# A change to a kernel

A Trainium2 kernel in Tile. Each change is traced through the code before it is run; then its result is given, and at the end why.

## The inputs

The reference program's inputs, by name, type and shape:

~~~text
x: float32 [8, 112, 512]
ctx_2048: float32 [8, 375, 512]
L0_attn_W_Q: float32 [16, 128, 512]
L0_attn_W_K: float32 [16, 128, 512]
L0_attn_W_V: float32 [16, 128, 512]
L0_attn_W_O: float32 [16, 512, 128]
L0_xattn_Wq: float32 [512, 512]
L0_xattn_Wg: float32 [512, 512]
L0_xattn_bg: float32 [512]
L0_xattn_Wkv: float32 [1024, 512]
L0_xattn_Wo: float32 [512, 512]
L0_ffn_router_weight: float32 [8, 512]
L0_ffn_router_bias: float32 [8]
L0_ffn_gate_up_proj: float32 [8, 512, 1024]
L0_ffn_gate_up_proj_bias: float32 [8, 1024]
L0_ffn_down_proj: float32 [8, 512, 512]
L0_ffn_down_proj_bias: float32 [8, 512]
~~~

## The kernel

This version passes the check below. Parts that the changes do not touch are left out, as marked.

~~~python
import itertools
import math
from contextlib import ExitStack
import concourse.bass as bass
import concourse.tile as tile
from concourse import mybir
from concourse._compat import with_exitstack
from concourse.masks import make_block_diagonal, make_identity
F32 = mybir.dt.float32
AF = mybir.ActivationFunctionType
I32 = mybir.dt.int32
U32 = mybir.dt.uint32
ALU = mybir.AluOpType
AX = mybir.AxisListType
ET = mybir.EngineType
ORDERED = {ET.PE, ET.DVE, ET.Activation, ET.SP}
P = 128
B, S, D = 8, 112, 512
T = B * S
NT = T // P
HALF = T // 2
C = D // P
NH, DH = 16, 128
G = 4
SC, NSC = 125, 3
XH = 32
E, I = 8, 512
W = 516
XF, XD, XS, XK = 512, 513, 514, 515
NB = T // P
NQ = 4
LISTS = ((5, 3), (6, 2), (NT, 16))
STEPS = 21
LN_EPS = 1e-5
X_EPS = 1e-6
ALPHA, LIMIT = 1.702, 7.0
@with_exitstack
def decoder_layer(ctx: ExitStack, tc: tile.TileContext, t_in: dict, out: bass.AP):
    nc = tc.nc
    const = ctx.enter_context(tc.tile_pool(name="const", bufs=1))
    keep = ctx.enter_context(tc.tile_pool(name="keep", bufs=1))
    wts = ctx.enter_context(tc.tile_pool(name="wts", bufs=1))
    small = ctx.enter_context(tc.tile_pool(name="small", bufs=4))
    dram = ctx.enter_context(
        tc.tile_pool(name="dram", bufs=1, space=bass.MemoryType.DRAM)
    )
    psum = ctx.enter_context(
        tc.tile_pool(name="psum", bufs=4, space=bass.MemoryType.PSUM)
    )
    def bank(name: str, tag: str = "mm"):
        return psum.tile([P, 512], F32, tag=tag, name=name)
    slab = [wts.tile([P, C, 512], F32, name=f"slab{i}") for i in range(9)]
    drawn = itertools.cycle(range(8))
    def weights(which: str, i: int, at=None):
        w = slab[next(drawn) if at is None else at]
        nc.sync.dma_start(out=w.rearrange("p c n -> p (c n)"), in_=t_in[which][i])
        return w
    xe = keep.tile([P, NT, W], F32, tag="xn", name="xn")
    xn = xe[:, :, :D]
    for t in range(NT):
        nc.scalar.dma_start(out=xn[:, t, :], in_=t_in["x"][t * P : (t + 1) * P, :])
    ident = const.tile([P, P], F32, name="ident")
    make_identity(nc, ident)
    bdmask = const.tile([P, P], F32, name="bdmask")
    make_block_diagonal(nc, bdmask, XH)
    ones = const.tile([P, 1], F32, name="ones")
    nc.vector.memset(ones, 1.0)
    eps = const.tile([P, 1], F32, name="eps")
    nc.vector.memset(eps, LN_EPS)
    def counting(name: str, shape, pattern):
        c = const.tile(shape, F32, name=name)
        nc.gpsimd.iota(
            c,
            pattern=pattern,
            base=0,
            channel_multiplier=0,
            allow_small_or_imprecise_dtypes=True,
        )
        return c
    before = const.tile([P, P], F32, name="before")
    nc.gpsimd.memset(before, 1.0)
    nc.gpsimd.affine_select(
        out=before,
        in_=before,
# ... lines 85 to 90 left out
    allones = const.tile([P, P], F32, name="allones")
# ... lines 92 to 113 left out
    store = dram.tile([(E * NB + 1) * P, W], F32, name="store")
    total = dram.tile([T + P, D], F32, name="total")
# ... lines 116 to 123 left out
    )
    flat = slab[8].rearrange("p c n -> p (c n)")
    gub, gubT = flat[:, 640 : 640 + 16 * C], flat[: 16 * C, 768 : 768 + P]
    nc.scalar.dma_start(out=gub, in_=t_in["gub"])
    gubs = dram.tile([E, 2 * I], F32, name="gubs")
    def turn_biases():
        ps = bank("gubps", "aux")
        nc.tensor.transpose(ps[: 16 * C, :P], gub, ident)
        nc.scalar.copy(gubT, ps[: 16 * C, :P])
        nc.scalar.dma_start(
            out=gubs.rearrange("e (r p) -> (e r) p", p=P), in_=gubT
        )
    def clear(n: int):
        if n < E:
            part = store[n * T : (n + 1) * T, :].rearrange("(b p) w -> p b w", p=P)
            nc.sync.dma_start(
                out=part, in_=blank.unsqueeze(1).broadcast_to([P, NB, W])
            )
        else:
            nc.sync.dma_start(out=store[E * T :, :], in_=blank)
            nc.sync.dma_start(
                out=total.rearrange("(b p) w -> p b w", p=P),
                in_=blank[:, :D].unsqueeze(1).broadcast_to([P, NT + 1, D]),
            )
    def transposed(name: str):
        xT = keep.tile([P, C, T], F32, tag="xT", name=name)
        for t in range(NT):
            ps = bank(f"{name}_ps{t}")
            for c in range(C):
                nc.tensor.transpose(
                    ps[:, c * P : (c + 1) * P], xn[:, t, c * P : (c + 1) * P], ident
                )
            src = ps.rearrange("p (c n) -> p c n", c=C)
            if t % 2:
                nc.scalar.copy(xT[:, :, t * P : (t + 1) * P], src)
            else:
                nc.vector.tensor_copy(xT[:, :, t * P : (t + 1) * P], src)
        return xT
    def layernorm(t: int, name: str):
        st = small.tile([P, 6], F32, tag="st", name=f"st_{name}_{t}")
        nc.vector.bn_stats(st, xn[:, t, :])
        mv = small.tile([P, 2], F32, tag="mv", name=f"mv_{name}_{t}")
        nc.vector.bn_aggr(mv, st)
        sd = small.tile([P, 1], F32, tag="sd", name=f"sd_{name}_{t}")
        nc.scalar.activation(sd, mv[:, 1:2], AF.Sqrt, bias=eps)
        rstd = small.tile([P, 1], F32, tag="rstd", name=f"rstd_{name}_{t}")
        nc.vector.reciprocal(rstd, sd)
        nc.vector.tensor_scalar(
            xn[:, t, :], xn[:, t, :], mv[:, 0:1], rstd, ALU.subtract, ALU.mult
        )
    def feature_map(dst, ps, tmp):
        nc.vector.tensor_scalar_min(tmp, ps, 0.0)
        nc.scalar.activation(tmp, tmp, AF.Exp)
        nc.vector.scalar_tensor_tensor(dst, ps, 0.0, tmp, ALU.max, ALU.add)
    def project_and_add(aT, w, tag: str, tiles=range(NT)):
        for t in tiles:
            ps = bank(f"{tag}_{t}")
            for c in range(C):
                nc.tensor.matmul(
                    ps,
                    aT[:, c, t * P : (t + 1) * P],
                    w[:, c, :],
                    start=(c == 0),
                    stop=(c == C - 1),
                )
            nc.vector.tensor_add(xn[:, t, :], xn[:, t, :], ps)
            yield t
    xT = transposed("x0T")
    turn_biases()
    with tc.tile_pool(name="att", bufs=2) as att:
        def project_v(g: int):
            w = weights("wv", g)
            v = att.tile([S, B, 512], F32, tag="v", name=f"v_{g}")
            for b in range(B):
                ps = bank(f"vps_{g}_{b}")
                for c in range(C):
                    nc.tensor.matmul(
                        ps[:S, :],
                        xT[:, c, b * S : (b + 1) * S],
                        w[:, c, :],
                        start=(c == 0),
                        stop=(c == C - 1),
                    )
                if b % 2:
                    nc.scalar.copy(v[:, b, :], ps[:S, :])
                else:
                    nc.vector.tensor_copy(v[:, b, :], ps[:S, :])
            return v
        def patterns(h: int, wq, wk):
            hl = h % G
            qk = {}
            for half in range(2):
                for n, w in (("q", wq), ("k", wk)):
                    if half == 0:
                        qk[n] = att.tile([P, T], F32, tag=n, name=f"{n}_{h}")
                    ps = bank(f"{n}ps_{h}_{half}")
                    cols = slice(half * HALF, (half + 1) * HALF)
                    for c in range(C):
                        nc.tensor.matmul(
                            ps[:, :HALF],
                            w[:, c, hl * DH : (hl + 1) * DH],
                            xT[:, c, cols],
                            start=(c == 0),
                            stop=(c == C - 1),
                        )
                    if n == "q":
                        nc.scalar.copy(qk[n][:, cols], ps[:, :HALF])
                    else:
                        nc.vector.tensor_copy(qk[n][:, cols], ps[:, :HALF])
            pats = []
            for half in range(2):
                ps = bank(f"sps_{h}_{half}", "aux")
                for i in range(4):
                    rows = slice((half * 4 + i) * S, (half * 4 + i + 1) * S)
                    nc.tensor.matmul(
                        ps[:S, i * S : (i + 1) * S],
                        qk["q"][:, rows],
                        qk["k"][:, rows],
                        start=True,
                        stop=True,
                    )
                p = att.tile([S, 4, S], F32, tag="p", name=f"p_{h}_{half}", bufs=5)
                nc.scalar.activation(
                    p.rearrange("s b m -> s (b m)"),
                    ps[:S, :HALF],
                    AF.Copy,
                    scale=1.0 / math.sqrt(DH),
                )
                nc.gpsimd.affine_select(
                    out=p,
                    in_=p,
                    pattern=[[0, 4], [-1, S]],
                    compare_op=ALU.is_ge,
                    fill=-1e9,
                    base=0,
                    channel_multiplier=1,
                )
                nm = small.tile([S, 4], F32, tag="nm", name=f"nm_{h}_{half}")
                nc.vector.tensor_reduce(nm, p, AX.X, ALU.max, negate=True)
                nc.vector.tensor_add(p, p, nm.unsqueeze(2).broadcast_to([S, 4, S]))
                nc.scalar.activation(p, p, AF.Exp)
                rs = small.tile([S, 4], F32, tag="rs", name=f"rs_{h}_{half}")
                nc.vector.tensor_reduce(rs, p, AX.X, ALU.add)
                nc.vector.reciprocal(rs, rs)
                nc.vector.tensor_mul(p, p, rs.unsqueeze(2).broadcast_to([S, 4, S]))
                pats.append(p)
            return pats
        def mix(h: int, pats, v, zT):
            hl = h % G
            for half, p in enumerate(pats):
# ... lines 274 to 278 left out
                pT = att.tile([S, HALF], F32, tag="pT", name=f"pT_{h}_{half}")
                nc.scalar.copy(pT, pps[:S, :HALF])
                zps = bank(f"zps_{h}_{half}", "aux")
                for i in range(4):
                    nc.tensor.matmul(
                        zps[:, i * S : (i + 1) * S],
                        v[:, half * 4 + i, hl * DH : (hl + 1) * DH],
# ... lines 286 to 291 left out
                )
        behind = None
        v = wq = wk = wo = zT = None
        for h in range(NH + 1):
            if h < NH:
                g = h // G
                if h % G == 0:
                    v = project_v(g)
                    wq, wk = weights("wq", g), weights("wk", g)
                    wo = weights("wo", g)
                if 2 <= h < E + 3:
                    clear(h - 2)
                pats = patterns(h, wq, wk)
            if behind is not None:
                hb, pats_b, v_b, wo_b = behind
                if hb % G == 0:
                    zT = keep.tile(
                        [P, G, T], F32, tag="big", name=f"zT_{hb}", bufs=2
                    )
                mix(hb, pats_b, v_b, zT)
# ... lines 312 to 317 left out
    rw = const.tile([P, C, E], F32, name="rw")
    nc.scalar.dma_start(out=rw.rearrange("p c e -> p (c e)"), in_=t_in["rw"])
    rb = const.tile([P, E], F32, name="rb")
    nc.scalar.dma_start(out=rb, in_=t_in["rb"].partition_broadcast(P))
    db = const.tile([E, D], F32, name="db")
    nc.scalar.dma_start(out=db, in_=t_in["db"])
    sT = const.tile([E, T], F32, name="sT")
    rows = const.tile([P, NT, 2], I32, name="rows")
    def route(t: int):
        x2T = side.tile([P, C, P], F32, tag="x2T", name=f"x2T_{t}")
        ps = bank(f"x2T_ps{t}", "aux")
# ... lines 329 to 339 left out
        def piece(name: str, n: int, dtype=F32):
            return small.tile([P, n], dtype, tag=name, name=f"{name}_{t}")
# ... lines 342 to 349 left out
        first, both = piece("first", E), piece("both", E)
# ... lines 351 to 369 left out
        nc.vector.tensor_sub(rows[:, t, 1:2], w2[:, 1:2], w2[:, 0:1])
        d = piece("d", 1)
        nc.vector.tensor_sub(d, m8[:, 1:2], m8[:, 0:1])
        ex = piece("ex", 2)
        nc.scalar.activation(ex[:, 1:2], d, AF.Exp)
        nc.vector.tensor_scalar_add(ex[:, 0:1], ex[:, 1:2], 1.0)
# ... lines 376 to 379 left out
        for k in range(2):
            put = nc.gpsimd.indirect_dma_start(
                out=store,
                out_offset=bass.IndirectOffsetOnAxis(ap=rows[:, t, k : k + 1], axis=0),
                in_=xe[:, t, :],
                in_offset=None,
            )
            if t + k:
                tc.declare_no_dep(put.ins, group="puts", reason="rows differ")
            tc.add_to_no_dep_group("puts", put.ins)
        sco = piece("sco", E)
        nc.vector.tensor_scalar_mul(sco, both, xe[:, t, XS : XS + 1])
        nc.vector.scalar_tensor_tensor(
            sco, first, xe[:, t, XD : XD + 1], sco, ALU.mult, ALU.add
        )
        yield
        sps = bank(f"sTps_{t}", "aux")
        nc.tensor.matmul(sps[:E, :P], sco, ident, start=True, stop=True)
        nc.scalar.copy(sT[:, t * P : (t + 1) * P], sps[:E, :P])
    es = const.tile([P, STEPS], F32, name="es")
    eb = const.tile([P, 3, STEPS], I32, name="eb")
    taken = const.tile([P, len(LISTS) + 1, E + 1], F32, name="taken")
    nc.vector.memset(taken, 0.0)
    def list_blocks(i: int):
        t, n = LISTS[i]
        last = i == len(LISTS) - 1
        steps = slice(sum(m for _, m in LISTS[:i]), sum(m for _, m in LISTS[: i + 1]))
        had = taken[:, i, :]
        def each(name: str):
            return const.tile([P, E], F32, name=f"{name}_{i}")
        def summed(out, e_last):
            nc.vector.tensor_reduce(out, e_last, AX.X, ALU.add)
        def per_step(e_row):
            return e_row.unsqueeze(1).broadcast_to([P, n, E])
        count, left, upto_e, jump = each("count"), each("left"), each("upto_e"), each("jump")
        nc.vector.tensor_sub(count, upto[:, t, :], upto[:, 0, :])
        cmp = const.tile([P, E, NB], F32, name=f"cmp_{i}")
        nc.vector.tensor_tensor(
            cmp,
            count.unsqueeze(2).broadcast_to([P, E, NB]),
            blocks7,
            ALU.is_gt if last else ALU.is_ge,
        )
        summed(left, cmp if last else cmp[:, :, 1:])
        nc.vector.tensor_sub(left, left, had[:, :E])
        nc.vector.tensor_tensor_scan(
            upto_e, allones[:, :E], left, 0.0, ALU.mult, ALU.add
        )
        past = const.tile([P, n, E], F32, name=f"past_{i}")
        nc.vector.tensor_tensor(past, per_step(upto_e), place[i], ALU.is_le)
        nc.vector.tensor_sub(jump, had[:, 1:], had[:, :E])
        nc.vector.tensor_sub(jump, jump, left)
        nc.vector.tensor_scalar_add(jump, jump, float(NB))
        summed(es[:, steps], past)
        nc.vector.tensor_scalar_min(es[:, steps], es[:, steps], float(E - 1))
        nc.vector.tensor_copy(eb[:, 0, steps], es[:, steps])
        nc.vector.tensor_mul(past, past, per_step(jump))
        blk = const.tile([P, n], F32, name=f"blk_{i}")
        summed(blk, past)
        nc.vector.tensor_add(blk, blk, place[i][:, :, 0])
        nc.vector.tensor_scalar(
            eb[:, 1, steps], blk, had[:, 0:1], float(E * NB), ALU.add, ALU.min
        )
        if last:
            el = es[:, steps]
            nc.vector.tensor_tensor(
                eb[:, 2, steps.start + NQ :], el[:, NQ:], el[:, :-NQ], ALU.not_equal
            )
        else:
            got = each("got")
            nc.vector.tensor_sub(got, upto_e, left)
            nc.vector.tensor_scalar(got, got, -1.0, float(n), ALU.mult, ALU.add)
            nc.vector.tensor_scalar_max(got, got, 0.0)
            nc.vector.tensor_tensor(got, got, left, ALU.min)
            nc.vector.tensor_add(taken[:, i + 1, :E], got, had[:, :E])
    side = ctx.enter_context(tc.tile_pool(name="side", bufs=1))
    xblk = [side.tile([P, W], F32, name=f"xblk{i}") for i in range(NQ + 1)]
    chains = []
    def tick():
        for chain in list(chains):
            if next(chain, "done") == "done":
                chains.remove(chain)
    def settle(n: int):
        while len(chains) > n:
            tick()
    with tc.tile_pool(name="cross", bufs=2) as cr:
        wkv = [weights("wkv", 0, 6), weights("wkv", 1, 7)]
        bg = const.tile([P, C], F32, name="bg")
        nc.sync.dma_start(out=bg, in_=t_in["bg"])
        kv = {}
        def load_context(b: int):
            cT = cr.tile([P, C, SC * NSC], F32, tag="cT", name=f"cT_{b}")
            nc.sync.dma_start(
                out=cT, in_=t_in["ctxT"][b].rearrange("(c p) s -> p c s", p=P)
            )
            kf = cr.tile([SC, NSC, 512], F32, tag="kf", name=f"kf_{b}")
            vs = cr.tile([SC, NSC, 512], F32, tag="vs", name=f"vs_{b}")
            kv[b] = (cT, kf, vs)
        def project_context(b: int, sc: int, n: int):
            cT, kf, vs = kv[b]
            ps = bank(f"kvps_{b}_{sc}_{n}")
            for c in range(C):
                nc.tensor.matmul(
                    ps[:SC, :],
                    cT[:, c, sc * SC : (sc + 1) * SC],
                    wkv[n][:, c, :],
                    start=(c == 0),
                    stop=(c == C - 1),
                )
            if n == 0:
                tmp = cr.tile([SC, 512], F32, tag="tmp", name=f"kt_{b}_{sc}")
                nc.vector.tensor_scalar_min(tmp, ps[:SC, :], 0.0)
                nc.scalar.activation(tmp, tmp, AF.Exp)
                kv[b, sc] = ps, tmp
            else:
                nc.scalar.copy(vs[:, sc, :], ps[:SC, :])
                ps, tmp = kv[b, sc]
                nc.vector.scalar_tensor_tensor(
                    kf[:, sc, :], ps[:SC, :], 0.0, tmp, ALU.max, ALU.add
                )
        def summarize(b: int):
            _, kf, vs = kv[b]
            kvps = bank(f"sumps_{b}", "aux")
            for g in range(C):
                cols = slice(g * P, (g + 1) * P)
                for sc in range(NSC):
                    nc.tensor.matmul(
                        kvps[:, cols],
                        kf[:, sc, cols],
                        vs[:, sc, cols],
                        start=(sc == 0),
                        stop=(sc == NSC - 1),
                    )
            ksps = bank(f"ksps_{b}", "aux")
            for g in range(C):
                for sc in range(NSC):
                    nc.tensor.matmul(
                        ksps[:, g : g + 1],
                        kf[:, sc, g * P : (g + 1) * P],
                        ones[:SC, :],
                        start=(sc == 0),
                        stop=(sc == NSC - 1),
                    )
            mask = bdmask.unsqueeze(1).broadcast_to([P, C, P])
            bdkv = cr.tile([P, C, P], F32, tag="bdkv", name=f"bdkv_{b}")
            nc.vector.tensor_mul(bdkv, mask, kvps.rearrange("p (g e) -> p g e", g=C))
            bdks = cr.tile([P, C, P], F32, tag="bdks", name=f"bdks_{b}")
            nc.vector.tensor_mul(
                bdks, mask, ksps[:, :C].unsqueeze(2).broadcast_to([P, C, P])
            )
            return bdkv, bdks
        def attend(b: int, bdkv, bdks, qf, gate):
            rows = slice(b * S, (b + 1) * S)
            dps = bank(f"dps_{b}", "aux")
            nps = bank(f"nps_{b}", "aux")
            for ps, w in ((dps, bdks), (nps, bdkv)):
                for g in range(C):
                    nc.tensor.matmul(
                        ps[:, g * S : (g + 1) * S],
                        w[:, g, :],
                        qf[:, g, rows],
                        start=True,
                        stop=True,
                    )
            z = cr.tile([P, C, S], F32, tag="z", name=f"z_{b}")
            zf = z.rearrange("p g s -> p (g s)")
            nc.vector.tensor_scalar_add(zf, dps[:, : C * S], X_EPS)
            nc.vector.reciprocal(zf, zf)
            nc.vector.tensor_mul(zf, zf, nps[:, : C * S])
            nc.vector.tensor_mul(gate[:, :, rows], gate[:, :, rows], z)
        load_context(0)
        for sc in range(NSC):
            for n in range(2):
                project_context(0, sc, n)
        wxq, wxg = weights("wxq", 0, 4), weights("wxg", 0, 5)
        wxo = weights("wxo", 0, 8)
        xT = transposed("x1T")
        qf = keep.tile([P, C, T], F32, tag="big", name="qf", bufs=2)
        gate = keep.tile([P, C, T], F32, tag="big", name="gate", bufs=2)
        for n, w in (("xq", wxq), ("xg", wxg)):
            for g in range(C):
                for half in range(2):
                    cols = slice(half * HALF, (half + 1) * HALF)
                    ps = bank(f"{n}ps_{g}_{half}")
                    for c in range(C):
                        nc.tensor.matmul(
                            ps[:, :HALF],
                            w[:, c, g * P : (g + 1) * P],
                            xT[:, c, cols],
                            start=(c == 0),
                            stop=(c == C - 1),
                        )
                    if n == "xq":
                        tmp = cr.tile([P, HALF], F32, tag="tmp", name=f"qt_{g}_{half}")
                        feature_map(qf[:, g, cols], ps[:, :HALF], tmp)
                    else:
                        nc.scalar.activation(
                            gate[:, g, cols], ps[:, :HALF], AF.Sigmoid, bias=bg[:, g : g + 1]
                        )
        biases = keep.tile([P, NQ, 2 * I], F32, tag="xT", name="biases")
        blocks = store.rearrange("(n p) w -> n p w", p=P)
        inside = "clamped where it is computed"
        def fetch_weights(s: int):
            q = s % NQ
            e = nc.values_load(
                eb[0:1, 0, s : s + 1],
                engines=[mybir.EngineType.SP],
                min_val=0,
                max_val=E - 1,
                skip_runtime_bounds_check_because=inside,
            )
            cond = None
            if s >= STEPS - late + NQ:
                cond = nc.values_load(
                    eb[0:1, 2, s : s + 1],
                    engines=[mybir.EngineType.SP],
                    min_val=0,
                    max_val=1,
                    skip_runtime_bounds_check_because=inside,
                )
            ws = slab[3 * q : 3 * q + 3]
            for w, n in zip(ws, ("wg", "wu", "wd")):
                nc.sync.dma_start(
                    out=w.rearrange("p c n -> p (c n)"),
                    in_=t_in[n][bass.ds(e, 1)].rearrange("o p n -> (o p) n"),
                    cond=cond,
                )
            nc.sync.dma_start(
                out=biases[:, q, :],
                in_=gubs[bass.ds(e, 1), :].broadcast_to([P, 2 * I]),
                cond=cond,
            )
            return (*ws, biases[:, q, :])
        def fetch_tokens(s: int):
            n = nc.values_load(
                eb[0:1, 1, s : s + 1],
                engines=[mybir.EngineType.Pool],
                min_val=0,
                max_val=E * NB,
                skip_runtime_bounds_check_because=inside,
            )
            xb = xblk[s % len(xblk)]
            nc.gpsimd.dma_start(
                out=xb, in_=blocks[bass.ds(n, 1)].rearrange("o p w -> (o p) w")
            )
            return xb
        def close(t: int):
            for _ in project_and_add(gate, wxo, "xops", (t,)):
                layernorm(t, "ln2")
            yield
            yield
            yield from route(t)
            if t == LISTS[0][0] - 1:
                yield
                list_blocks(0)
                ahead_w.extend(fetch_weights(s) for s in range(2))
                ahead_x.extend(fetch_tokens(s) for s in range(LISTS[0][1]))
            elif t == LISTS[1][0] - 1:
                yield
                list_blocks(1)
                ahead_x.extend(fetch_tokens(s) for s in range(LISTS[0][1], NQ + 1))
            elif t == NT - 1:
                yield
                list_blocks(2)
        load_context(1)
        ahead_w, ahead_x = [], []
        in_order = ctx.enter_context(tc.manual_schedule(engines=ORDERED))
        for b in range(B):
            more = b + 1 < B
            if more:
                project_context(b + 1, 0, 0)
                tick()
            sums = summarize(b)
            tick()
            if more:
                project_context(b + 1, 0, 1)
                tick()
            attend(b, *sums, qf, gate)
            tick()
            if more:
                project_context(b + 1, 1, 0)
                tick()
            if 0 < b < B - 1:
                chains.append(close(b - 1))
                tick()
            if more:
                for sc, n in ((1, 1), (2, 0), (2, 1)):
                    project_context(b + 1, sc, n)
                    tick()
            if b + 2 < B:
                load_context(b + 2)
    with tc.tile_pool(name="moe", bufs=2, reuse_waits="tile") as moe:
        for tag in ("bT", "aT"):
            for i in range(2):
                moe.tile([P, C, P], F32, tag=tag, name=f"{tag}_{-1 - i}")
        slab.extend(
            moe.tile([P, C, 512], F32, name=f"slab{i}", bufs=1) for i in range(9, 12)
        )
        def transposed_block(name: str, src):
            ps = bank(f"{name}_ps", "aux")
            for c in range(C):
                nc.tensor.transpose(
                    ps[:, c * P : (c + 1) * P], src[:, c * P : (c + 1) * P], ident
                )
            out = moe.tile([P, C, P], F32, tag=name[:2], name=name)
            nc.scalar.copy(out.rearrange("p c n -> p (c n)"), ps)
            return out
        def start(s: int):
            xb, (wg, wu, wd, bias) = ahead_x.pop(0), ahead_w.pop(0)
            st = {"w": (wg, wu), "wd": wd, "bias": bias}
            st["bT"] = transposed_block(f"bT_{s}", xb)
            st["num"] = small.tile([P, 1], I32, tag="num", name=f"num_{s}")
            nc.vector.tensor_copy(st["num"], xb[:, XK : XK + 1])
            st["score"] = small.tile([P, 1], F32, tag="score", name=f"score_{s}")
            nc.vector.scalar_tensor_tensor(
                st["score"],
                xb[:, XF : XF + 1],
                es[:, s : s + 1],
                xb[:, XD : XD + 1],
                ALU.is_equal,
                ALU.mult,
            )
            nc.vector.tensor_add(st["score"], st["score"], xb[:, XS : XS + 1])
            st["key"] = xb[:, XK : XK + 1]
            return st
        def project(s: int, st, k: int):
            ps = bank(f"gups_{s}_{k}")
            for c in range(C):
                nc.tensor.matmul(
                    ps,
                    st["bT"][:, c, :],
                    st["w"][k][:, c, :],
                    start=(c == 0),
                    stop=(c == C - 1),
                )
            a = moe.tile([P, I], F32, tag=f"gu{k}", name=f"gu_{s}_{k}")
            nc.vector.tensor_add(a, ps, st["bias"][:, k * I : (k + 1) * I])
            if k == 0:
                nc.vector.tensor_scalar_min(a, a, LIMIT)
                sg = moe.tile([P, I], F32, tag="sg", name=f"sg_{s}")
                nc.scalar.activation(sg, a, AF.Sigmoid, scale=ALPHA)
                st["g"], st["sg"] = a, sg
            else:
                nc.vector.tensor_scalar(a, a, LIMIT, -LIMIT, ALU.min, ALU.max)
                nc.vector.tensor_mul(st["g"], st["g"], st["sg"])
                nc.vector.scalar_tensor_tensor(
                    st["g"], a, 1.0, st["g"], ALU.add, ALU.mult
                )
        def down(s: int, st):
            ps = bank(f"yps_{s}", "aux")
            for c in range(C):
                nc.tensor.matmul(
                    ps,
                    st["aT"][:, c, :],
                    st["wd"][:, c, :],
                    start=(c == 0),
                    stop=(c == C - 1),
                )
            if s == STEPS - 1:
                finish(ps, st)
                return
            y = moe.tile([P, D], F32, tag="y", name=f"y_{s}")
            nc.vector.tensor_scalar_mul(y, ps, st["score"])
            nc.gpsimd.indirect_dma_start(
                out=total,
                out_offset=bass.IndirectOffsetOnAxis(ap=st["num"], axis=0),
                in_=y,
                in_offset=None,
                compute_op=ALU.add,
            )
        def finish(ps, st):
            tail = keep.tile([P, C, T], F32, tag="big", name="tail", bufs=2)
# ... lines 752 to 760 left out
            y = moe.tile([P, D], F32, tag="y", name="y_last")
            nc.scalar.copy(y, ps)
            nc.vector.tensor_scalar(
                own, token, st["key"], st["score"], ALU.is_equal, ALU.mult
            )
            for t in range(NT):
                cols = slice(t * P, (t + 1) * P)
                tot = tots[:, t % 3 * D : (t % 3 + 1) * D]
                nc.sync.dma_start(out=tot, in_=total[cols, :])
                nc.gpsimd.tensor_add(xn[:, t, :], xn[:, t, :], tot)
                ps = bank(f"fin_{t}")
                nc.tensor.matmul(ps, sT[:, cols], db, start=True, stop=False)
                nc.tensor.matmul(ps, own[:, cols], y, start=False, stop=True)
                nc.vector.tensor_add(xn[:, t, :], xn[:, t, :], ps)
                layernorm(t, "ln3")
                nc.sync.dma_start(out=out[cols, :], in_=xn[:, t, :])
        chains.append(close(NT - 1))
        steps = [start(0)]
        tick()
        ahead_w += [fetch_weights(s) for s in range(2, NQ)]
        for s in range(STEPS + 1):
            st = steps[s] if s < STEPS else None
            before_ = steps[s - 1] if s else None
            if st:
                project(s, st, 0)
                tick()
            if before_:
                before_["aT"] = transposed_block(f"aT_{s - 1}", before_["g"])
            if s + 1 < STEPS:
                steps.append(start(s + 1))
                if s == 2:
                    settle(0)
                if s >= 2 and s + 3 < STEPS:
                    ahead_x.append(fetch_tokens(s + 3))
            if st:
                project(s, st, 1)
                tick()
            if before_:
                down(s - 1, before_)
                tick()
                if s - 1 + NQ < STEPS:
                    ahead_w.append(fetch_weights(s - 1 + NQ))
def _blocks(a):
    n = a.shape[0]
    return a.reshape(n, C, P, 512).transpose(0, 2, 1, 3).reshape(n, P, C * 512)
def _laid_out(i):
    def columns(a):
        return a.reshape(D, -1, 512).transpose(1, 0, 2)
    w_q, w_k, w_v = (
        i[f"L0_attn_W_{n}"].reshape(NH * DH, D).transpose(1, 0) for n in "QKV"
    )
    gu, gub = i["L0_ffn_gate_up_proj"], i["L0_ffn_gate_up_proj_bias"]
    return {
        "x": i["x"].reshape(T, D),
        "ctxT": i["ctx_2048"].transpose(0, 2, 1),
        "wq": _blocks(columns(w_q)),
        "wk": _blocks(columns(w_k)),
        "wv": _blocks(columns(w_v)),
        "wo": _blocks(i["L0_attn_W_O"].transpose(0, 2, 1).reshape(NH // G, G * DH, D)),
        "wkv": _blocks(columns(i["L0_xattn_Wkv"].transpose(1, 0))),
# ... lines 821 to 832 left out
def kernel(**inputs):
# ... lines 834 to 838 left out
    for name, a in _laid_out({k: _np.asarray(v) for k, v in inputs.items()}).items():
        a = _np.ascontiguousarray(a)
        arrays[f"in_{name}_dram"] = a
        args[name] = nc.dram_tensor(
            f"in_{name}_dram", a.shape, mybir.dt.from_np(a.dtype), kind="ExternalInput"
        ).ap()
    out = nc.dram_tensor("out_dram", (T, D), F32, kind="ExternalOutput").ap()
# ... lines 846 to 850 left out
~~~

## The check

Each version is built for the chip and then run in the instruction-level simulator with its race detector on. The run must end, and the outputs must be finite and agree with the reference within bounds. A version can fail by a data race, a semaphore race, a deadlock, NaN or inf, wrong values, a read of memory that it has not written, or a refusal by the build. The simulator fills memory that was never written with NaN and refuses most reads of bytes that still belong to an earlier tile. Tile gives a tile its slot at its first write; tiles of one tag take their slots in the order in which the code first writes them, while other ready work may be reordered; a deadlock over slots is found when the kernel is built.

## Change 1, to the kernel above

~~~diff
--- before.py
+++ after.py
@@ -57,14 +57,16 @@
         return w
     xe = keep.tile([P, NT, W], F32, tag="xn", name="xn")
     xn = xe[:, :, :D]
-    for t in range(NT):
-        nc.scalar.dma_start(out=xn[:, t, :], in_=t_in["x"][t * P : (t + 1) * P, :])
+    wv0 = slab[next(drawn)]
+    nc.scalar.dma_start(out=xn[:, 0, :], in_=t_in["x"][:P, :])
+    for c in range(C):
+        nc.sync.dma_start(out=wv0[:, c, :], in_=t_in["wv"][0][:, c * 512 : (c + 1) * 512])
+    for t in range(1, NT):
+        nc.sync.dma_start(out=xn[:, t, :], in_=t_in["x"][t * P : (t + 1) * P, :])
     ident = const.tile([P, P], F32, name="ident")
     make_identity(nc, ident)
     bdmask = const.tile([P, P], F32, name="bdmask")
     make_block_diagonal(nc, bdmask, XH)
-    ones = const.tile([P, 1], F32, name="ones")
-    nc.vector.memset(ones, 1.0)
     eps = const.tile([P, 1], F32, name="eps")
     nc.vector.memset(eps, LN_EPS)
     def counting(name: str, shape, pattern):
@@ -145,8 +147,7 @@
                 out=total.rearrange("(b p) w -> p b w", p=P),
                 in_=blank[:, :D].unsqueeze(1).broadcast_to([P, NT + 1, D]),
             )
-    def transposed(name: str):
-        xT = keep.tile([P, C, T], F32, tag="xT", name=name)
+    def transposing(xT, name: str):
         for t in range(NT):
             ps = bank(f"{name}_ps{t}")
             for c in range(C):
@@ -158,7 +159,7 @@
                 nc.scalar.copy(xT[:, :, t * P : (t + 1) * P], src)
             else:
                 nc.vector.tensor_copy(xT[:, :, t * P : (t + 1) * P], src)
-        return xT
+            yield t
     def layernorm(t: int, name: str):
         st = small.tile([P, 6], F32, tag="st", name=f"st_{name}_{t}")
         nc.vector.bn_stats(st, xn[:, t, :])
@@ -188,13 +189,16 @@
                 )
             nc.vector.tensor_add(xn[:, t, :], xn[:, t, :], ps)
             yield t
-    xT = transposed("x0T")
-    turn_biases()
+    xT = keep.tile([P, C, T], F32, tag="xT", name="x0T")
+    turned = transposing(xT, "x0T")
     with tc.tile_pool(name="att", bufs=2) as att:
         def project_v(g: int):
-            w = weights("wv", g)
+            w = weights("wv", g) if g else wv0
             v = att.tile([S, B, 512], F32, tag="v", name=f"v_{g}")
             for b in range(B):
+                next(turned, None)
+                if b == 1:
+                    next(turned, None)
                 ps = bank(f"vps_{g}_{b}")
                 for c in range(C):
                     nc.tensor.matmul(
@@ -299,6 +303,8 @@
                     v = project_v(g)
                     wq, wk = weights("wq", g), weights("wk", g)
                     wo = weights("wo", g)
+                if h == 1:
+                    turn_biases()
                 if 2 <= h < E + 3:
                     clear(h - 2)
                 pats = patterns(h, wq, wk)
@@ -387,11 +393,15 @@
             if t + k:
                 tc.declare_no_dep(put.ins, group="puts", reason="rows differ")
             tc.add_to_no_dep_group("puts", put.ins)
-        sco = piece("sco", E)
+        return first, both
+    def keep_scores(t: int, first, both):
+        sco = small.tile([P, E], F32, tag="sco", name=f"sco_{t}")
+        yield
         nc.vector.tensor_scalar_mul(sco, both, xe[:, t, XS : XS + 1])
         nc.vector.scalar_tensor_tensor(
             sco, first, xe[:, t, XD : XD + 1], sco, ALU.mult, ALU.add
         )
+        yield
         yield
         sps = bank(f"sTps_{t}", "aux")
         nc.tensor.matmul(sps[:E, :P], sco, ident, start=True, stop=True)
@@ -453,12 +463,13 @@
             nc.vector.tensor_tensor(got, got, left, ALU.min)
             nc.vector.tensor_add(taken[:, i + 1, :E], got, had[:, :E])
     side = ctx.enter_context(tc.tile_pool(name="side", bufs=1))
-    xblk = [side.tile([P, W], F32, name=f"xblk{i}") for i in range(NQ + 1)]
-    chains = []
+    xblk = [side.tile([P, W], F32, name=f"xblk{i}") for i in range(NQ)]
+    chains, later = [], []
     def tick():
-        for chain in list(chains):
-            if next(chain, "done") == "done":
-                chains.remove(chain)
+        for several in (later, chains):
+            for chain in list(several):
+                if next(chain, "done") == "done":
+                    several.remove(chain)
     def settle(n: int):
         while len(chains) > n:
             tick()
@@ -467,13 +478,18 @@
         bg = const.tile([P, C], F32, name="bg")
         nc.sync.dma_start(out=bg, in_=t_in["bg"])
         kv = {}
+        values = [
+            cr.tile([SC, NSC, C, P + 1], F32, name=f"values{i}", bufs=1) for i in range(2)
+        ]
+        for v in values:
+            nc.gpsimd.memset(v[:, :, :, P:], 1.0)
         def load_context(b: int):
             cT = cr.tile([P, C, SC * NSC], F32, tag="cT", name=f"cT_{b}")
             nc.sync.dma_start(
                 out=cT, in_=t_in["ctxT"][b].rearrange("(c p) s -> p c s", p=P)
             )
             kf = cr.tile([SC, NSC, 512], F32, tag="kf", name=f"kf_{b}")
-            vs = cr.tile([SC, NSC, 512], F32, tag="vs", name=f"vs_{b}")
+            vs = values[b % 2]
             kv[b] = (cT, kf, vs)
         def project_context(b: int, sc: int, n: int):
             cT, kf, vs = kv[b]
@@ -492,41 +508,36 @@
                 nc.scalar.activation(tmp, tmp, AF.Exp)
                 kv[b, sc] = ps, tmp
             else:
-                nc.scalar.copy(vs[:, sc, :], ps[:SC, :])
+                nc.scalar.copy(
+                    vs[:, sc, :, :P], ps[:SC, :].rearrange("p (g e) -> p g e", g=C)
+                )
                 ps, tmp = kv[b, sc]
                 nc.vector.scalar_tensor_tensor(
                     kf[:, sc, :], ps[:SC, :], 0.0, tmp, ALU.max, ALU.add
                 )
         def summarize(b: int):
             _, kf, vs = kv[b]
-            kvps = bank(f"sumps_{b}", "aux")
-            for g in range(C):
-                cols = slice(g * P, (g + 1) * P)
-                for sc in range(NSC):
-                    nc.tensor.matmul(
-                        kvps[:, cols],
-                        kf[:, sc, cols],
-                        vs[:, sc, cols],
-                        start=(sc == 0),
-                        stop=(sc == NSC - 1),
-                    )
-            ksps = bank(f"ksps_{b}", "aux")
-            for g in range(C):
-                for sc in range(NSC):
-                    nc.tensor.matmul(
-                        ksps[:, g : g + 1],
-                        kf[:, sc, g * P : (g + 1) * P],
-                        ones[:SC, :],
-                        start=(sc == 0),
-                        stop=(sc == NSC - 1),
-                    )
-            mask = bdmask.unsqueeze(1).broadcast_to([P, C, P])
             bdkv = cr.tile([P, C, P], F32, tag="bdkv", name=f"bdkv_{b}")
-            nc.vector.tensor_mul(bdkv, mask, kvps.rearrange("p (g e) -> p g e", g=C))
             bdks = cr.tile([P, C, P], F32, tag="bdks", name=f"bdks_{b}")
-            nc.vector.tensor_mul(
-                bdks, mask, ksps[:, :C].unsqueeze(2).broadcast_to([P, C, P])
-            )
+            mask = bdmask.unsqueeze(1).broadcast_to([P, 2, P])
+            for i in range(2):
+                ps = bank(f"sumps_{b}_{i}", "aux")
+                sums = ps[:, : 2 * (P + 1)].rearrange("p (g e) -> p g e", g=2)
+                for j in range(2):
+                    g = 2 * i + j
+                    for sc in range(NSC):
+                        nc.tensor.matmul(
+                            sums[:, j, :],
+                            kf[:, sc, g * P : (g + 1) * P],
+                            vs[:, sc, g, :],
+                            start=(sc == 0),
+                            stop=(sc == NSC - 1),
+                        )
+                pair = slice(2 * i, 2 * i + 2)
+                nc.vector.tensor_mul(
+                    bdks[:, pair, :], mask, sums[:, :, P:].broadcast_to([P, 2, P])
+                )
+                nc.vector.tensor_mul(bdkv[:, pair, :], mask, sums[:, :, :P])
             return bdkv, bdks
         def attend(b: int, bdkv, bdks, qf, gate):
             rows = slice(b * S, (b + 1) * S)
@@ -553,7 +564,9 @@
                 project_context(0, sc, n)
         wxq, wxg = weights("wxq", 0, 4), weights("wxg", 0, 5)
         wxo = weights("wxo", 0, 8)
-        xT = transposed("x1T")
+        xT = keep.tile([P, C, T], F32, tag="xT", name="x1T")
+        for _ in transposing(xT, "x1T"):
+            pass
         qf = keep.tile([P, C, T], F32, tag="big", name="qf", bufs=2)
         gate = keep.tile([P, C, T], F32, tag="big", name="gate", bufs=2)
         for n, w in (("xq", wxq), ("xg", wxg)):
@@ -580,6 +593,10 @@
         blocks = store.rearrange("(n p) w -> n p w", p=P)
         inside = "clamped where it is computed"
         def fetch_weights(s: int):
+            for fetched in fetch_in_parts(s):
+                pass
+            return fetched
+        def fetch_in_parts(s: int):
             q = s % NQ
             e = nc.values_load(
                 eb[0:1, 0, s : s + 1],
@@ -598,18 +615,23 @@
                     skip_runtime_bounds_check_because=inside,
                 )
             ws = slab[3 * q : 3 * q + 3]
-            for w, n in zip(ws, ("wg", "wu", "wd")):
+            def load(w, n: str):
                 nc.sync.dma_start(
                     out=w.rearrange("p c n -> p (c n)"),
                     in_=t_in[n][bass.ds(e, 1)].rearrange("o p n -> (o p) n"),
                     cond=cond,
                 )
+            load(ws[0], "wg")
+            load(ws[1], "wu")
             nc.sync.dma_start(
                 out=biases[:, q, :],
                 in_=gubs[bass.ds(e, 1), :].broadcast_to([P, 2 * I]),
                 cond=cond,
             )
-            return (*ws, biases[:, q, :])
+            fetched = (*ws, biases[:, q, :])
+            yield fetched
+            load(ws[2], "wd")
+            yield fetched
         def fetch_tokens(s: int):
             n = nc.values_load(
                 eb[0:1, 1, s : s + 1],
@@ -628,66 +650,30 @@
                 layernorm(t, "ln2")
             yield
             yield
-            yield from route(t)
+            first_both = yield from route(t)
             if t == LISTS[0][0] - 1:
-                yield
                 list_blocks(0)
                 ahead_w.extend(fetch_weights(s) for s in range(2))
                 ahead_x.extend(fetch_tokens(s) for s in range(LISTS[0][1]))
             elif t == LISTS[1][0] - 1:
-                yield
                 list_blocks(1)
-                ahead_x.extend(fetch_tokens(s) for s in range(LISTS[0][1], NQ + 1))
+                ahead_x.append(fetch_tokens(LISTS[0][1]))
             elif t == NT - 1:
-                yield
                 list_blocks(2)
-        load_context(1)
-        ahead_w, ahead_x = [], []
-        in_order = ctx.enter_context(tc.manual_schedule(engines=ORDERED))
-        for b in range(B):
-            more = b + 1 < B
-            if more:
-                project_context(b + 1, 0, 0)
-                tick()
-            sums = summarize(b)
-            tick()
-            if more:
-                project_context(b + 1, 0, 1)
-                tick()
-            attend(b, *sums, qf, gate)
-            tick()
-            if more:
-                project_context(b + 1, 1, 0)
-                tick()
-            if 0 < b < B - 1:
-                chains.append(close(b - 1))
-                tick()
-            if more:
-                for sc, n in ((1, 1), (2, 0), (2, 1)):
-                    project_context(b + 1, sc, n)
-                    tick()
-            if b + 2 < B:
-                load_context(b + 2)
-    with tc.tile_pool(name="moe", bufs=2, reuse_waits="tile") as moe:
-        for tag in ("bT", "aT"):
-            for i in range(2):
-                moe.tile([P, C, P], F32, tag=tag, name=f"{tag}_{-1 - i}")
-        slab.extend(
-            moe.tile([P, C, 512], F32, name=f"slab{i}", bufs=1) for i in range(9, 12)
-        )
-        def transposed_block(name: str, src):
+            later.append(keep_scores(t, *first_both))
+        def transposed_block(name: str, src, pool, tag: str):
             ps = bank(f"{name}_ps", "aux")
             for c in range(C):
                 nc.tensor.transpose(
                     ps[:, c * P : (c + 1) * P], src[:, c * P : (c + 1) * P], ident
                 )
-            out = moe.tile([P, C, P], F32, tag=name[:2], name=name)
+            out = pool.tile([P, C, P], F32, tag=tag, name=name)
             nc.scalar.copy(out.rearrange("p c n -> p (c n)"), ps)
             return out
-        def start(s: int):
+        def start(s: int, *home):
             xb, (wg, wu, wd, bias) = ahead_x.pop(0), ahead_w.pop(0)
             st = {"w": (wg, wu), "wd": wd, "bias": bias}
-            st["bT"] = transposed_block(f"bT_{s}", xb)
+            st["bT"] = transposed_block(f"bT_{s}", xb, *home)
             st["num"] = small.tile([P, 1], I32, tag="num", name=f"num_{s}")
             nc.vector.tensor_copy(st["num"], xb[:, XK : XK + 1])
             st["score"] = small.tile([P, 1], F32, tag="score", name=f"score_{s}")
@@ -702,6 +688,51 @@
             nc.vector.tensor_add(st["score"], st["score"], xb[:, XS : XS + 1])
             st["key"] = xb[:, XK : XK + 1]
             return st
+        load_context(1)
+        ahead_w, ahead_x = [], []
+        in_order = ctx.enter_context(tc.manual_schedule(engines=ORDERED))
+        for b in range(B):
+            more = b + 1 < B
+            if more:
+                project_context(b + 1, 0, 0)
+                tick()
+            else:
+                steps = [start(0, side, "bT")]
+                third = fetch_in_parts(2)
+                ahead_w.append(next(third))
+                tick()
+            sums = summarize(b)
+            tick()
+            if more:
+                project_context(b + 1, 0, 1)
+                tick()
+            attend(b, *sums, qf, gate)
+            tick()
+            if more:
+                project_context(b + 1, 1, 0)
+                tick()
+            if b == LISTS[0][0]:
+                chains.append(close(b - 1))
+                tick()
+            if more:
+                project_context(b + 1, 1, 1)
+                tick()
+            if 0 < b < B - 1 and b != LISTS[0][0]:
+                chains.append(close(b - 1))
+                tick()
+            if more:
+                for n in range(2):
+                    project_context(b + 1, 2, n)
+                    tick()
+            if b + 2 < B:
+                load_context(b + 2)
+    with tc.tile_pool(name="moe", bufs=2, reuse_waits="tile") as moe:
+        for tag in ("bT", "aT"):
+            for i in range(2):
+                moe.tile([P, C, P], F32, tag=tag, name=f"{tag}_{-1 - i}")
+        slab.extend(
+            moe.tile([P, C, 512], F32, name=f"slab{i}", bufs=1) for i in range(9, 12)
+        )
         def project(s: int, st, k: int):
             ps = bank(f"gups_{s}_{k}")
             for c in range(C):
@@ -774,10 +805,6 @@
                 nc.vector.tensor_add(xn[:, t, :], xn[:, t, :], ps)
                 layernorm(t, "ln3")
                 nc.sync.dma_start(out=out[cols, :], in_=xn[:, t, :])
-        chains.append(close(NT - 1))
-        steps = [start(0)]
-        tick()
-        ahead_w += [fetch_weights(s) for s in range(2, NQ)]
         for s in range(STEPS + 1):
             st = steps[s] if s < STEPS else None
             before_ = steps[s - 1] if s else None
@@ -785,16 +812,24 @@
                 project(s, st, 0)
                 tick()
             if before_:
-                before_["aT"] = transposed_block(f"aT_{s - 1}", before_["g"])
+                before_["aT"] = transposed_block(f"aT_{s - 1}", before_["g"], moe, "aT")
             if s + 1 < STEPS:
-                steps.append(start(s + 1))
+                steps.append(start(s + 1, moe, "bT"))
+                if s == 1:
+                    tick()
                 if s == 2:
                     settle(0)
-                if s >= 2 and s + 3 < STEPS:
+                if s >= 1 and s + 3 < STEPS:
                     ahead_x.append(fetch_tokens(s + 3))
             if st:
                 project(s, st, 1)
-                tick()
+                if s == 0:
+                    settle(0)
+                    chains.append(close(NT - 1))
+                tick()
+                if s == 0:
+                    next(third)
+                    ahead_w.append(fetch_weights(3))
             if before_:
                 down(s - 1, before_)
                 tick()
~~~

### Trace

1. Hunks in order.
- Startup loads: `wv0 = slab[next(drawn)]` is filled by four sync DMAs, x tile 0 goes on scalar and tiles 1 to 6 on sync. `ones` is removed.
- `transposed` becomes the generator `transposing(xT, name)`, driven from `project_v`. `turn_biases` moves to h == 1.
- The end of `route` moves to `keep_scores`, in a new list `later`; `route` returns `first, both`.
- `xblk` goes from 5 to 4 tiles. `vs` becomes two persistent `values` tiles [125, 3, 4, 129] with a ones column.
- `summarize` uses two "aux" banks, each holding two groups of 129 columns.
- `fetch_weights` is split into parts. `start(0)` moves to b == 7 with its home in `side`; `close(NT - 1)` moves to s == 0; token fetches begin at s == 1.

2. Weight slabs at startup. `drawn` gives 0 first, and previously `weights("wv", 0)` was the first draw, so later draws keep their slabs. Each DMA moves columns c*512 to (c+1)*512 of a [P, 2048] block into `wv0[:, c, :]`, [P, 512] on both sides. Every slab part is written before `project_v(0)` reads it.

3. Does `project_v(0)` read columns of xT not yet written? b=0 turns tile 0 and reads columns 0..111. b=1 turns tiles 1 and 2 and reads 112..223, in tiles 0 and 1. b=2 turns 3 and reads 224..335, in tiles 1 and 2. b=5 turns 6 and reads 560..671, in tiles 4 and 5. b=7 reads 784..895, in tile 6. `patterns` follows with all seven written. Each write stands ahead of its readers.

4. `turn_biases` at h == 1 reads `gub`, columns 640..703 of slab 8, and writes `gubT` from column 768. Attention draws only slabs 0..7. `weights("wxo", 0, 8)` comes after attention, so tracking makes it wait for the `gubs` DMA. The first `gubs` read is `fetch_weights(0)`, far later. The location of `blank` is left out, but its bytes are not moved.

5. `ones`: its only printed reader, the `ksps` matmul, is gone. `allones` is a separate tile.

6. `values`. The column `v[:, :, :, P:]` is set to 1.0 by Pool in SBUF; ScalarE writes `vs[:, sc, :, :P]` with shape [125, 4, 128] from a bank viewed the same way. Every one of the 129 columns is written before `summarize(0)`. Is a tile overwritten while still read? `project_context(b + 1, ...)` writes `values[(b+1) % 2]`; `summarize(b)` reads the other. `summarize(b-1)`, which reads the same tile, is traced earlier, so ScalarE waits on those matmuls. Nothing rewrites the ones column.

7. PSUM in `summarize`. `sums` takes 258 fp32, 1032 bytes of a 2048-byte bank. Group j=0 writes 0..128, j=1 writes 129..257. The j=1 `start` clears the has_written bits of the whole bank; the Trainium skill's PSUM page says data is kept, and group j=0 has already had its third matmul. No later accumulate lands in j=0, so its sums stand. Each DVE multiply has one PSUM input, which that page allows. `sums[:, :, P:]` is [P, 2, 1] broadcast to [P, 2, 128]; the products match the old key sums and values.

8. Space. A `values` tile is 6192 bytes against 6144, so two add 96 (128 if padded to 32). `side` drops 2064 and gains `bT` of 2048; `ones` goes. Net growth is under 100 bytes, and the total cannot be formed because constants are left out.

9. Route and later. `first_both = yield from route(t)` needs `route` still to be a generator; the yields printed there have moved, and the rest of the body is partly left out. The verdict does not rest on a guess there. `keep_scores` takes four `next` calls; `first`, `both` and `sco` have four slots each, and closes are about ten ticks apart, so a slot is not wanted again before its read. `tick` runs `later` first, so a new entry starts at the next tick. The last, t = 6, is added by `settle(0)` at s == 2 at the latest, with some 18 steps of ticks before `finish` reads `sT`.

10. Are the lists ready for `start(0)` at b == 7? `close(4)` is appended at b == 5: ticks there are append, (1,1), (2,0), (2,1), four. b == 6 gives 00, summarize, 01, attend, 10, 11, append, 20, 21, nine. Thirteen calls precede `start(0)`, two spent before `route`; the old code had fifteen before its `start(0)`. A `route` with more than about ten yields would be needed to empty the pop; its text is partly left out.

11. Gate coverage for the earlier close. At b == 5, `attend(5)` covers columns up to 671, and tile 4 needs up to 639. At b == 6, 783 against 767 for tile 5. Tile 6 is closed at s == 0, after `attend(7)`. During the b == 5 append `kvps_6_1_0` is held while `xops` takes another "mm" bank: two of four, so PE is not blocked.

12. `fetch_in_parts(2)` at b == 7 overwrites slabs 6 and 7, the `wkv` pair. Their last readers are `project_context(7, 2, 0)` and `(7, 2, 1)`, traced at b == 6. Slab 8 still holds `wxo`; `next(third)` comes after `chains.append(close(NT - 1))` and `tick()`, whose first trip issues the last `wxo` matmuls. The SP wait is on PE work ahead in order, so no cycle. Slab 8 is read as `wd` in `down(2)` at s == 3. Slabs 9..11 are appended before `fetch_weights(3)`.

13. List dependencies. Step 3 belongs to list 1; `close(5)` is drained by `settle(0)` at s == 0 before `fetch_weights(3)`, if the ticks have not finished it already. Step 4's tokens come at s == 1 and its weights after `down(0)` at s == 1, both list 1. Step 5's tokens come at s == 2 after list 2 is finished, by `settle(0)` at the latest; its weights at the end of s == 2.

14. Four `xblk` tiles. Tokens 0, 1, 2 come from list 0, 3 from list 1. At s == 1, `start(2)` has run and step 4 goes to `xblk[0]`, read by `start(0)`. In a middle trip, s=10, step 13 goes to `xblk[1]`, last used by step 9. Last fetch: s == 17, step 20, `xblk[0]`; `st["key"]` of step 20 stays valid for `finish`. Other steps read copied `num` and `score`. The FIFO order is 0,1,2,3,4,5, with no empty pop: `start(3)` at s == 2 takes 3.

15. `bT_0` in `side` is a sole user of its slot, read by `project(0, ...)`. `num_0` and `score_0` live until `down(0)` with three tiles of each tag at most. `moe` slots still wait on released cross tiles, all of whose readers are traced before.

16. Weighing. No fault follows from the printed lines. The riskiest new access is the `wd` load into slab 8 over `wxo`; the `tick()` after appending `close(NT - 1)` closes it. The remaining doubts are the partly unseen `route` and SBUF space. The forecast is that the version will pass.

Verdict before the run: it passes the check (chance of passing: 85 in 100).

### Result

The version passed the check. It also gave the right result on a Trainium2 chip.

## Why change 1 passed

A near version read memory that it had not written, or went out of bounds:

~~~text
RuntimeError: Attempt to read data for sbuf tensor eb_2054 (id: 230) accessed memory that's uninitialized
~~~

From that version to this one (the hunks that bear on the fault; 8 others are left out):

~~~diff
--- before.py
+++ after.py
@@ -392,9 +394,13 @@
                 tc.declare_no_dep(put.ins, group="puts", reason="rows differ")
             tc.add_to_no_dep_group("puts", put.ins)
-        sco = piece("sco", E)
+        return first, both
+    def keep_scores(t: int, first, both):
+        sco = small.tile([P, E], F32, tag="sco", name=f"sco_{t}")
+        yield
         nc.vector.tensor_scalar_mul(sco, both, xe[:, t, XS : XS + 1])
         nc.vector.scalar_tensor_tensor(
             sco, first, xe[:, t, XD : XD + 1], sco, ALU.mult, ALU.add
         )
+        yield
         yield
         sps = bank(f"sTps_{t}", "aux")
@@ -635,17 +651,42 @@
             yield
             yield
-            yield from route(t)
+            first_both = yield from route(t)
             if t == LISTS[0][0] - 1:
-                yield
                 list_blocks(0)
                 ahead_w.extend(fetch_weights(s) for s in range(2))
                 ahead_x.extend(fetch_tokens(s) for s in range(LISTS[0][1]))
             elif t == LISTS[1][0] - 1:
-                yield
                 list_blocks(1)
-                ahead_x.extend(fetch_tokens(s) for s in range(LISTS[0][1], NQ + 1))
+                ahead_x.append(fetch_tokens(LISTS[0][1]))
             elif t == NT - 1:
-                yield
                 list_blocks(2)
+            later.append(keep_scores(t, *first_both))
+        def transposed_block(name: str, src, pool, tag: str):
+            ps = bank(f"{name}_ps", "aux")
+            for c in range(C):
+                nc.tensor.transpose(
+                    ps[:, c * P : (c + 1) * P], src[:, c * P : (c + 1) * P], ident
+                )
+            out = pool.tile([P, C, P], F32, tag=tag, name=name)
+            nc.scalar.copy(out.rearrange("p c n -> p (c n)"), ps)
+            return out
+        def start(s: int, *home):
+            xb, (wg, wu, wd, bias) = ahead_x.pop(0), ahead_w.pop(0)
+            st = {"w": (wg, wu), "wd": wd, "bias": bias}
+            st["bT"] = transposed_block(f"bT_{s}", xb, *home)
+            st["num"] = small.tile([P, 1], I32, tag="num", name=f"num_{s}")
+            nc.vector.tensor_copy(st["num"], xb[:, XK : XK + 1])
+            st["score"] = small.tile([P, 1], F32, tag="score", name=f"score_{s}")
+            nc.vector.scalar_tensor_tensor(
+                st["score"],
+                xb[:, XF : XF + 1],
+                es[:, s : s + 1],
+                xb[:, XD : XD + 1],
+                ALU.is_equal,
+                ALU.mult,
+            )
+            nc.vector.tensor_add(st["score"], st["score"], xb[:, XS : XS + 1])
+            st["key"] = xb[:, XK : XK + 1]
+            return st
         load_context(1)
         ahead_w, ahead_x = [], []
@@ -656,4 +697,9 @@
                 project_context(b + 1, 0, 0)
                 tick()
+            else:
+                steps = [start(0, side, "bT")]
+                third = fetch_in_parts(2)
+                ahead_w.append(next(third))
+                tick()
             sums = summarize(b)
             tick()
@@ -784,6 +806,4 @@
                 layernorm(t, "ln3")
                 nc.sync.dma_start(out=out[cols, :], in_=xn[:, t, :])
-        steps = [start(0)]
-        ahead_w += [fetch_weights(s) for s in range(2, NQ)]
         for s in range(STEPS + 1):
             st = steps[s] if s < STEPS else None
@@ -791,18 +811,24 @@
             if st:
                 project(s, st, 0)
-                if s == 0:
-                    chains.append(close(NT - 1))
                 tick()
             if before_:
-                before_["aT"] = transposed_block(f"aT_{s - 1}", before_["g"])
+                before_["aT"] = transposed_block(f"aT_{s - 1}", before_["g"], moe, "aT")
             if s + 1 < STEPS:
-                steps.append(start(s + 1))
+                steps.append(start(s + 1, moe, "bT"))
+                if s == 1:
+                    tick()
                 if s == 2:
                     settle(0)
-                if s >= 2 and s + 3 < STEPS:
+                if s >= 1 and s + 3 < STEPS:
                     ahead_x.append(fetch_tokens(s + 3))
             if st:
                 project(s, st, 1)
-                tick()
+                if s == 0:
+                    settle(0)
+                    chains.append(close(NT - 1))
+                tick()
+                if s == 0:
+                    next(third)
+                    ahead_w.append(fetch_weights(3))
             if before_:
                 down(s - 1, before_)
~~~

The easiest place to break was the read of `eb` by `fetch_weights(3)`. Step 3 belongs to the second entry of `LISTS`, so `eb[0:1, 0, s : s + 1]` is written only by `list_blocks(1)`, inside `close(5)`. The rule comes from the code: a generator traces its writes only when `next` calls reach them.

In this version seven ticks come before the drain, three at b == 6 from its append on, three at b == 7 and one after `project(0, ...)`; `close(5)` ends on the fifth, at b == 7. Had it not ended by then, `settle(0)` would drain it, whatever `route` yields, before `ahead_w.append(fetch_weights(3))`.

The near version ran `ahead_w += [fetch_weights(s) for s in range(2, NQ)]` straight after the b loop. If its append at b == 6 stood where this version has it (those lines are not printed for the near version), `close(5)` had three calls at b == 6 and two at b == 7, five in all. It also still had a `yield` before `list_blocks(1)` and one before `sps`. The kernel before the change gave seven calls, through its earlier append at b == 6 and the `tick()` before the fetch.

The message names `eb` as uninitialized but not the element; likely it is column 3. Step 2 is in list 0, whose `close(4)` had at least fourteen ticks by then (fifteen if its append at b == 5 stood as early as it does here). The message and these counts imply that `list_blocks(1)` falls on the sixth or seventh call in the old order of yields.

The trace in hindsight. Step 13 came nearest: `list_blocks(1)` before `fetch_weights(3)` is the ordering that the near version lacked, but "`close(5)` is drained by `settle(0)` at s == 0 before `fetch_weights(3)`" is not exact, since with the two yields dropped the ticks had already finished `close(5)` at b == 7.

Step 16 ranked the `wd` load over `wxo` as riskiest; that load is closed by the line it names, but the near run broke at the `eb` read instead. Steps 9 and 10 rested on the partly left-out `route`. Step 10's thirteen calls before `start(0)` recount correctly, as do the old fifteen, and the pass settles that `route` needs few enough yields. The pass also settles the space sum left open in step 8.

To carry over. When work is advanced by generators and a fetch moves earlier, or yields or ticks are added or dropped, count the `next` calls before each read of a tile that a generator writes. Where the count depends on unseen yields, look for a drain such as `settle(0)` between the write and the read.
